# A change to a kernel

A Trainium2 kernel in raw Bass. Each change is traced through the code before it is run; then its result is given, and at the end why.

## The inputs

From the reference program:

~~~python
kernel_name = 'mk_conv_attn_hybrid_d2_conv_nchw256_r4_36733f'
~~~

The reference program's inputs, by name, type and shape:

~~~text
x: float32 [32, 64, 16, 16]
L0_conv_w1: float32 [576, 64]
L0_conv_b1: float32 [576]
L0_conv_w2: float32 [576, 64]
L0_conv_b2: float32 [576]
L0_conv_bias: float32 [64]
L1_attn_rotations: float32 [1, 64, 4, 4]
L1_attn_norm1_g: float32 [64]
L1_attn_norm1_b: float32 [64]
L1_attn_q_w: float32 [64, 64]
L1_attn_kv_w: float32 [64, 128]
L1_attn_norm2_g: float32 [64]
L1_attn_norm2_b: float32 [64]
L1_attn_fc1_w: float32 [64, 256]
L1_attn_fc1_b: float32 [256]
L1_attn_fc2_w: float32 [256, 64]
L1_attn_fc2_b: float32 [64]
L1_ffn_router_w: float32 [8, 64]
L1_ffn_w1: float32 [8, 682, 64]
L1_ffn_w2: float32 [8, 64, 682]
L1_ffn_w3: float32 [8, 682, 64]
~~~

## The kernel

This version passes the check below. Parts that the changes do not touch are left out, as marked.

~~~python
from contextlib import ExitStack
import concourse.bass as bass
from concourse import mybir
from concourse.bass import ds
P = 128
B, C, HH, WW = 32, 64, 16, 16
N = HH * WW
T = B * N
GB = 4
NG = B // GB
GT = GB * N
NJ = GT // P
HASHES, BUCKETS = 4, 8
M = HASHES * BUCKETS
HEADS = 8
DH = C // HEADS
DFF = 4 * C
NE = 8
HID = 682
CH = (HID + P - 1) // P
# ... lines 21 to 33 stand in the diff
ACT = mybir.ActivationFunctionType
F32 = mybir.dt.float32
U32 = mybir.dt.uint32
AX = mybir.AxisListType
CONSTS = dict(ident=P, pair_mean=P, before=P, ones=P, descend=BUCKETS, head_of=HEADS, v_mask=2 * C,
              v_heads=2 * HEADS, region=NE * NJ, scan_keep=NE * (NJ + 1), k_rows=T // MT, tile_no=1, tile_at=1,
              pad=2 * ROW, q_one=1, k_one=1)
SMALLS = dict(bias2=1, g1=1, b1=1, g2=1, b2=1, fc1_bias0=2, proj=C + M + 2 * C, fc1=DFF, fc2=2 * C, fc2_bias=C,
              router=NE)
def places_of(table):
    at, n = {}, 0
    for name, wide in table.items():
        at[name] = (n, n + wide)
        n += wide
    return at, n
CONST_AT, NCONST = places_of(CONSTS)
SMALL_AT, NSMALL = places_of(SMALLS)
def hybrid_block(nc, x, consts, smalls, weights, out):
    with ExitStack() as ctx:
        def sb(name, shape, dt=F32):
            return ctx.enter_context(nc.sbuf_tensor(name, shape, dt))
        def ps(name, shape, dt=F32):
            return ctx.enter_context(nc.psum_tensor(name, shape, dt))
        def sem(name):
            return ctx.enter_context(nc.semaphore(name))
        rows = nc.dram_tensor("expert_rows", (NE * REG + MT, ROW), F32).ap()
# ... lines 60 to 66 left out
        ident = const_of("ident")
        pair_mean = const_of("pair_mean")
        before = const_of("before")
# ... lines 70 to 124 left out
        n1t = sb("n1t", [C + 1, GT])
        qt = sb("qt", [C + 1, GT])
# ... lines 127 to 149 left out
        t2_all = sb("t2_all", [P, NG, NJ, C])
# ... lines 151 to 157 left out
        pk = sb("pk", [P, 2, NJ])
# ... lines 159 to 161 left out
        prest = sb("prest", [P, NJ, NE])
        gsum = sb("gsum", [P, NJ])
        grec = sb("grec", [P, NJ])
        picked = sb("picked", [P, NE, NJ + 1])
        passed = sb("passed", [P, NE, NJ + 1])
        posall = sb("posall", [P, NE, NJ])
        posk = sb("posk", [P, 2, NE, NJ])
# ... lines 169 to 175 stand in the diff
        tiles_end = sb("tiles_end", [P, NE])
        adjust = sb("adjust", [P, NE])
        past = sb("past", [P, NE])
        past_a = sb("past_a", [P, NE])
        n_past = sb("n_past", [P, 1])
        a_past = sb("a_past", [P, 1])
        pad_row = sb("pad_row", [P, NE], U32)
        tile_expert = sb("tile_expert", [P, 1], U32)
        tile_row = sb("tile_row", [P, 1], U32)
# ... lines 185 to 192 stand in the diff
        og = sb("og", [P, 2, 2 * N])
        bk0 = ps("bk0", [P, 512])
        bk12 = ps("bk12", [P, 2, 512])
        bk34 = ps("bk34", [P, 2, 512])
        bk56 = ps("bk56", [P, 2, 512])
        bk7 = ps("bk7", [P, 512])
        bk5, bk6 = bk56[:, 0, :], bk56[:, 1, :]
        t_ps = bk0[:, :]
        gmean_ps = bk0[:, 0:2]
        gvar_ps = bk0[:, 8:10]
        rot_ps = bk5[:, 0:256]
        pool_ps = bk5[:, 256:256 + C + 1]
        poolt_ps = bk5[0:C + 2, 384:512]
        av_ps = bk5[:, 0:4 * (C + HEADS)].rearrange("p (j c) -> p j c", j=4)
        k_ps = bk34[0:C + 1, 0, 0:P]
        v_ps = bk34[:, 0, 256:512].rearrange("p (b c) -> p b c", b=GB)
        fc1_ps = [bk7[:, :], bk6]
# ... lines 210 to 215 stand in the diff
        setup_ready = sem("setup_ready")
        proj_ready = sem("proj_ready")
        pe_setup = sem("pe_setup")
        dve_setup = sem("dve_setup")
        x_loaded = [sem(f"x_loaded{b}") for b in range(2)]
        x_used = sem("x_used")
        mean_ready = sem("mean_ready")
# ... lines 223 to 264 left out
        n2_turned = sem("n2_turned")
        n2t_ready = sem("n2t_ready")
        fc1_ready = sem("fc1_ready")
        hid_ready = sem("hid_ready")
        y_ready = sem("y_ready")
        t2_ready = sem("t2_ready")
        cent3_ready = sem("cent3_ready")
# ... lines 272 to 277 stand in the diff
        lsub_ready = sem("lsub_ready")
        lexp_ready = sem("lexp_ready")
        passed_ready = sem("passed_ready")
        pos_ready = sem("pos_ready")
        pos_counted = sem("pos_counted")
        sums_kept = sem("sums_kept")
        scattered = sem("scattered")
        a_step, b_step, c_step, d_step = sem("a_step"), sem("b_step"), sem("c_step"), sem("d_step")
        counted = sem("counted")
        sched_step = sem("sched_step")
        pads_ready = sem("pads_ready")
        sched_ready = sem("sched_ready")
        pads_written = sem("pads_written")
        xin_loaded = [sem(f"xin_loaded{b}") for b in range(SLOTS)]
        w_loaded = [sem(f"w_loaded{b}") for b in range(SLOTS)]
        y_scattered = [sem(f"y_scattered{b}") for b in range(SLOTS)]
        xt_turned = sem("xt_turned")
        xs_ready = sem("xs_ready")
        h1_ready = sem("h1_ready")
        h3_ready = sem("h3_ready")
# ... lines 298 to 303 stand in the diff
        t3_ready = sem("t3_ready")
        o_turned = sem("o_turned")
        og_ready = sem("og_ready")
        out_stored = [sem(f"out_stored{b}") for b in range(2)]
        x_groups = x.rearrange("b c h w -> (b c) (h w)").rearrange("(g s p) n -> g p s n", g=NG, s=2)
        out_groups = out.rearrange("b c h w -> (b c) (h w)").rearrange("(g s p) n -> g p s n", g=NG, s=2)
        block = ctx.enter_context(nc.Block())
        def write_pad(queue, row):
            queue.dma_start(rows[ds(row, MT), :].rearrange("(h p) w -> p h w", h=2), pad).then_inc(pads_written, 16)
        @block.sync
        def _(sp):
            def load_x(a):
                sp.dma_start(xg[:, a % 2, :, :, :].rearrange("p s h w -> p s (h w)"), x_groups[a])\
                    .then_inc(x_loaded[a % 2], 16)
            load_x(0)
            sp.dma_start(const[:, :], consts).then_inc(consts_loaded, 16)
            sp.dma_start(small[:, :], smalls).then_inc(smalls_loaded, 16)
            load_x(1)
            for a in range(2, NG):
                sp.wait_ge(x_used, a - 1)
                load_x(a)
            sp.wait_ge(pads_ready, 1)
            write_pad(sp, NE * REG)
# ... lines 327 to 333 stand in the diff
            def load_rows(t):
                wait(sp, y_scattered[t % SLOTS], 32 * (t // SLOTS))
                row = sp.value_load(tile_row[t:t + 1, 0:1], min_val=0, max_val=NE * REG)
                sp.dma_start(xin[:, t % SLOTS, :, :], rows[ds(row, MT), :].rearrange("(h p) w -> p h w", h=2))\
                    .then_inc(xin_loaded[t % SLOTS], 16)
            sp.wait_ge(sched_ready, 1)
            load_weights(0)
            load_weights(1)
            sp.wait_ge(pads_written, 16 * (NE + 1))
            sp.wait_ge(scattered, NG * 2 * NJ * 16)
            load_rows(0)
            load_rows(1)
            for t in range(2, NT):
                load_weights(t)
                load_rows(t)
            for b in range(SLOTS):
                sp.wait_ge(y_scattered[b], 32 * ((NT - b + SLOTS - 1) // SLOTS))
            res_v = results.rearrange("(k i j p) c -> i k p j c", k=2, i=NG, p=P)
            for i in range(NG):
                wait(sp, t3_sum, i - 1)
                for k in range(2):
                    sp.dma_start(res[:, i % 2, k, :, :], res_v[i, k]).then_inc(res_loaded[i % 2], 16)
        @block.gpsimd
        def _(pool):
            g = nc.gpsimd
            g.memset(q_aug[:, :], 0.0)
            g.memset(k_aug[:, :], 0.0)
            g.memset(c_mhalf[:, :], -0.5)
            g.memset(xpad[:, :, :, :], 0.0)
            g.memset(hsum[:, :, :, :], 0.0)
# ... lines 364 to 370 stand in the diff
                g.tensor_copy(vblk[:, b, :, C:C + HEADS], v_heads)
            g.tensor_copy(diag_g1[:, C:C + 1], small_of("b1", C))
            g.tensor_tensor(diag_g1[:, 0:C], ident[0:C, 0:C], g1.broadcast_to([C, C]), ALU.mult)
            rot = proj[:, C:C + M].rearrange("c (h n) -> c h n", h=HASHES)
            g.tensor_scalar(rot[:, :, BUCKETS // 2:], rot[:, :, 0:BUCKETS // 2], -1.0, None, ALU.mult)\
                .then_inc(setup_ready, 1)
            def group_rstd(a):
# ... lines 378 to 386 left out
            def token_sum(b):
                pool.wait_ge(tok_ready, b + 1)
                wait(pool, x2t_ready, b)
                g.tensor_tensor(u_tok[:, :, :], tok[:, :, :], fc2_bias.unsqueeze(1).broadcast_to([P, NJ, C]),
                                ALU.add).then_inc(tok_used, 1)
            def unit_sum(b):
                pool.wait_ge(tok_used, b + 1)
                pool.wait_ge(u_ready, b + 1)
                g.tensor_tensor(u_tok[:, :, :], u_tok[:, :, :], u[:, :, :], ALU.add).then_inc(ut_ready, 1)
            def residual(b):
                pool.wait_ge(att_read, 2 * b + 2)
                pool.wait_ge(ut_ready, b + 1)
                wait(pool, t2_ready, b)
# ... lines 400 to 406 stand in the diff
                for m in range(first, first + n):
# ... lines 408 to 414 stand in the diff
                run(late, scatter, 0, 3)
                run(b, unit_sum)
                run(a, group_rstd)
                run(late, scatter, 3, 7)
                run(c, late_rstd, 2)
                run(late, scatter, 10, 1)
# ... lines 421 to 426 stand in the diff
            for t in range(NT):
                pool.wait_ge(yout_ready, t + 1)
                pool.sem_inc(waited, 1)
                for h in range(2):
                    g.indirect_dma_start(
                        results[:, :],
                        bass.IndirectOffsetOnAxis(ap=xin[:, t % SLOTS, h, ROW - 1:ROW].bitcast(U32), axis=0),
                        yout[:, t % SLOTS, h, :], None, bounds_check=DUMP - 1, oob_is_err=False)\
                        .then_inc(y_scattered[t % SLOTS], 16)
        @block.tensor
        def _(pe):
            mm = nc.tensor.matmul
            turn = nc.tensor.transpose
            pe.wait_ge(setup_ready, 1)
            mm(bk12[0:C + 1, 0, 0:C + M + 2 * C], diag_g1[:, :], proj, start=True, stop=True)
            for a in range(2):
                last = mm(bk12[:, 1, a:a + 1], fc1_n[0:C, a * P:(a + 1) * P], b2, start=True, stop=True)
            last.then_inc(pe_setup, 1)
            pe.wait_ge(dve_setup, DVE_SETUP)
            def pair_means(a):
                wait(pe, n1t_ready, 2 * a)
                pe.wait_ge(mean_ready, a + 1)
                mm(gmean_ps, pair_mean, mv[:, :, 0], start=True, stop=True).then_inc(gmean_ready, 1)
            def pair_variances(a):
                pe.wait_ge(chvar_ready, a + 1)
                mm(gvar_ps, pair_mean, chvar[:, :], start=True, stop=True).then_inc(gvar_done, 1)
            def convolution(a, s):
                pe.wait_ge(conv_ready, a + 1)
                for f in range(2):
                    o = t_ps[:, (2 * s + f) * P:(2 * s + f + 1) * P]
                    h0 = f * HH // 2
                    mm(o, xres[:, s, h0:h0 + 8, :], ident, start=True, stop=False)
                    for dy in range(3):
                        last = mm(o, hsum[:, s, h0 + dy:h0 + dy + 8, :], ident, start=False, stop=dy == 2)
                if s == 1:
                    last.then_inc(t_ready, 1)
            def turn_n1(a):
                pe.wait_ge(n1_ready, a + 1)
                for h in range(2):
                    if h == 1:
                        pe.wait_ge(n1t_ready, 2 * a + 1)
                    for j in range(4):
                        last = turn(bk0[0:C + 1, j * P:(j + 1) * P], n1[:, 4 * h + j, :], ident)
                    last.then_inc(n1_turned, 1)
            def rotate(b):
                pe.wait_ge(n1t_ready, 2 * b + 2)
                wait(pe, att_read, 2 * b)
                for j in range(NJ):
                    last = mm(rot_ps[:, j * M:(j + 1) * M], n1t[:, j * P:(j + 1) * P], rot_aug[:, :],
                              start=True, stop=True)
                last.then_inc(rot_ready, 1)
            def queries(b):
                wait(pe, probt_ready, 4 * b)
                for h in range(2):
                    last = mm(bk34[0:C + 1, h, :], q_aug[:, :], n1t[:, h * 512:(h + 1) * 512], start=True, stop=True)
                last.then_inc(q_ready, 1)
            def bucket_sums(b):
                pe.wait_ge(onehot_ready, b + 1)
                oh_v = onehot[:, :, :].rearrange("p (j h) k -> p j (h k)", j=NJ)
                for m in range(GB):
                    for f in range(2):
                        j = 4 * (m // 2) + 2 * f + m % 2
                        last = mm(pool_ps[M * m:M * (m + 1), :], oh_v[:, j, :], n1[:, j, :],
                                  start=f == 0, stop=f == 1)
                last.then_inc(pool_ready, 1)
            def turn_pooled(b):
                pe.wait_ge(pooled_ready, b + 1)
                turn(poolt_ps, pooled[:, :], ident).then_inc(poolt_ready, 1)
            def keys_values(b):
                pe.wait_ge(pooledt_ready, b + 1)
                pe.wait_ge(qt_ready, b + 1)
                mm(k_ps, k_aug[:, :], pooled_t[:, :], start=True, stop=True)
                pe.wait_ge(rep_ready, b + 1)
                for m in range(GB):
                    last = mm(v_ps[:, m, :], pooled_rep[:, m, :, :].rearrange("c h m -> c (h m)"), v_aug[:, :],
                              start=True, stop=True)
                last.then_inc(kv_ready, 1)
            def scores(b, p):
                if p == 0:
                    pe.wait_ge(blk_ready, b + 1)
                if p == 1:
                    wait(pe, pos_ready, b - 1)
                if p >= 2:
                    pe.wait_ge(ssub_ready, 4 * b + p - 1)
                for bp in range(2):
                    j, m = 2 * p + bp, 2 * (p // 2) + bp
                    last = mm(bk12[:, p % 2, bp * 256:(bp + 1) * 256], qt[:, j * P:(j + 1) * P],
                              kblk[:, m, :, :].rearrange("c h m -> c (h m)"), start=True, stop=True)
                last.then_inc(s_ready, 1)
            def turn_prob(b, p):
                pe.wait_ge(prob_ready, 4 * b + p + 1)
                wait(pe, probt_ready, 4 * b + p - 1)
                for a in range(4):
                    last = turn(bk34[:, p % 2, a * P:(a + 1) * P], prob[:, p % 2, a, :], ident)
                last.then_inc(probt_turned, 1)
            def attend(b, p):
# ... lines 523 to 525 left out
                for bp in range(2):
                    m = 2 * (p // 2) + bp
                    for ch in range(2):
                        last = mm(av_ps[:, 2 * (p % 2) + bp, :], prob_t[:, p % 2, 2 * bp + ch, :],
                                  vblk[:, m, ch, :], start=ch == 0, stop=ch == 1)
                last.then_inc(av_ready, 1)
            def turn_n2(c):
                pe.wait_ge(n2_ready, c + 1)
                wait(pe, wt_ready, c)
                for q in range(NJ // 2):
                    last = turn(bk6[:, q * P:(q + 1) * P], n2[:, 2 * q:2 * q + 2, :].rearrange("p a c -> p (a c)"), ident)
                last.then_inc(n2_turned, 1)
            def fc1(c, a):
                pe.wait_ge(n2t_ready, c + 1)
                wait(pe, t2_ready, c)
                for par in range(2):
                    if a == 1:
                        pe.wait_ge(hid_ready, 4 * c + par + 1)
                    at = slice(par * C, (par + 1) * C)
                    mm(fc1_ps[par], fc1_s[at, a * P:(a + 1) * P], n2t[at, :], start=True, stop=True)\
                        .then_inc(fc1_ready, 1)
            def fc2(c):
                for par in range(2):
                    pe.wait_ge(hid_ready, 4 * c + 3 + par)
                    for q in range(NJ // 2):
                        for a in range(2):
                            last = mm(y_ps[:, 2 * q + par, :], hid[:, a, par, q * P:(q + 1) * P], fc2_s[:, a, :],
                                      start=a == 0, stop=a == 1)
                last.then_inc(y_ready, 1)
            def turn_wtok(c):
                pe.wait_ge(wtok_ready, c + 1)
                for q in range(NJ // 2):
                    last = turn(bk6[:, q * P:(q + 1) * P], wtok[:, 2 * q:2 * q + 2, :].rearrange("p a c -> p (a c)"), ident)
                last.then_inc(wt_turned, 1)
            def router(d):
                pe.wait_ge(wt_ready, d + 1)
                wait(pe, ssub_ready, min(4 * (d + 2), 4 * NG))
                for q in range(NJ // 2):
                    for par in range(2):
                        at = slice(par * C, (par + 1) * C)
                        last = mm(l_ps[:, par, q, :], wtok_t[at, q * P:(q + 1) * P], router_t[at, :],
                                  start=True, stop=True)
                last.then_inc(router_ready, 1)
            def places(d):
                pe.wait_ge(passed_ready, d + 1)
                mm(pos_ps, before, picked[:, :, 1:NJ + 1], start=True, stop=False)
                mm(pos_ps, ones, passed[:, :, 0:NJ], start=False, stop=True).then_inc(pos_counted, 1)
# ... lines 573 to 597 left out
                run(b, attend, 2)
                run(b, turn_prob, 3)
                run(b, attend, 3)
                run(c, turn_wtok)
                run(a, turn_n1)
            pipeline(iteration)
            pe.wait_ge(sums_kept, NG)
            mm(bk7[:, 0:NE], ones, picked[:, :, 0], start=True, stop=True).then_inc(counted, 1)
# ... lines 606 to 655 stand in the diff
                for a in range(4):
                    last = turn(bk12[:, i % 2, a * P:(a + 1) * P], t3[:, i % 2, 2 * a:2 * a + 2, :], ident)
                last.then_inc(o_turned, 1)
        @block.scalar
        def _(act):
            f = nc.scalar.activation
            def store_tokens(a):
                act.wait_ge(t_ready, a + 1)
                wait(act, tok_used, a)
                f(tok[:, :, :], t_ps.rearrange("p (j c) -> p j c", j=NJ), ACT.Copy).then_inc(tok_ready, 1)
# ... lines 666 to 668 left out
            def store_n1t(a, h):
                act.wait_ge(n1_turned, 2 * a + h + 1)
                f(n1t[:, h * 512:(h + 1) * 512], bk0[0:C + 1, :], ACT.Copy).then_inc(n1t_ready, 1)
            def store_queries(b):
                act.wait_ge(q_ready, b + 1)
                f(qt[:, :], bk34[0:C + 1, :, :].rearrange("c a n -> c (a n)"), ACT.Copy).then_inc(qt_ready, 1)
            def repeat_pooled(b):
                act.wait_ge(pooledt_ready, b + 1)
                for m in range(GB):
                    ins = f(pooled_rep[:, m, :, :],
                            pooled_t[0:C + 1, M * m:M * (m + 1)].unsqueeze(1).broadcast_to([C + 1, 4, M]), ACT.Copy)
                ins.then_inc(rep_ready, 1)
            def exponentials(b, p):
                act.wait_ge(ssub_ready, 4 * b + p + 1)
                wait(act, probt_turned, 4 * b + p - 1)
# ... lines 684 to 686 left out
            def store_prob(b, p):
                act.wait_ge(probt_turned, 4 * b + p + 1)
                wait(act, av_ready, 4 * b + p - 1)
                f(prob_t[:, p % 2, :, :].rearrange("p a n -> p (a n)"), bk34[:, p % 2, :], ACT.Copy)\
# ... lines 691 to 694 left out
            def store_n2t(c):
                act.wait_ge(n2_turned, c + 1)
                f(n2t[:, :], bk6, ACT.Copy).then_inc(n2t_ready, 1)
            def gelus(c, a):
                for par in range(2):
                    act.wait_ge(fc1_ready, 4 * c + 2 * a + par + 1)
                    wait(act, y_ready, c)
                    f(hid[:, a, par, :], fc1_ps[par], ACT.Gelu, bias=fc1_bias[:, a:a + 1]).then_inc(hid_ready, 1)
            def squares3(c):
                act.wait_ge(cent3_ready, c + 1)
                f(sq_c[:, :, :], cent_c[:, :, :], ACT.Square).then_inc(sq3_ready, 1)
            def store_wtok(c):
                act.wait_ge(wt_turned, c + 1)
                wait(act, router_ready, c)
# ... lines 709 to 715 stand in the diff
            def iteration(a=None, b=None, c=None, d=None, late=None):
                run(d, router_exp)
                run(b, store_queries)
                run(b, repeat_pooled)
                run(c, store_n2t)
                run(c, gelus, 0)
                run(c, gelus, 1)
# ... lines 723 to 735 left out
                run(a, store_n1t, 0)
                run(b, squares2)
                run(a, store_n1t, 1)
            pipeline(iteration)
            act.wait_ge(pads_ready, 1)
            for e in range(NE // 2, NE):
                write_pad(act, act.value_load(pad_row[0:1, e:e + 1], min_val=0, max_val=NE * REG - MT))
# ... lines 743 to 758 stand in the diff
                f(og[:, i % 2, :], bk12[:, i % 2, :], ACT.Copy).then_inc(og_ready, 1)
                act.wait_ge(og_ready, i + 1)
                act.dma_start(out_groups[i], og[:, i % 2, :].rearrange("p (s n) -> p s n", s=2))\
                    .then_inc(out_stored[i % 2], 16)
            for b in range(2):
                act.wait_ge(out_stored[b], 16 * (NG // 2))
        @block.vector
        def _(dve):
            v = nc.vector
            tt = v.tensor_tensor
            def wide(col, n):
                return col.unsqueeze(2).broadcast_to([col.shape[0], col.shape[1], n])
            dve.wait_ge(consts_loaded, 16)
            dve.wait_ge(smalls_loaded, 16)
            v.tensor_scalar(fc1_s[:, :], fc1_n, g2, None, ALU.mult).then_inc(dve_setup, 1)
            dve.wait_ge(pe_setup, 1)
            v.tensor_copy(q_aug[:, 0:C], bk12[0:C + 1, 0, 0:C])
            v.tensor_copy(q_aug[:, C:C + 1], const_of("q_one", C + 1))
            v.tensor_copy(rot_aug[:, :], bk12[0:C + 1, 0, C:C + M])
            v.tensor_copy(k_aug[0:C + 1, 0:C], bk12[0:C + 1, 0, C + M:2 * C + M])
            v.tensor_copy(k_aug[:, C:C + 1], const_of("k_one", C + 2))
            v.tensor_copy(v_aug[:, :], bk12[0:C + 1, 0, 2 * C + M:3 * C + M])
            tt(fc1_bias[:, :], bk12[:, 1, 0:2], fc1_bias0, ALU.add).then_inc(dve_setup, 1)
# ... lines 782 to 784 left out
            def chained(stage):
                def done(ins):
                    count[stage] += 1
                    ins.then_inc(step_sem[stage], 1)
# ... lines 789 to 798 left out
            def channel_variances(a):
# ... lines 800 to 802 left out
                done(tt(dmean[:, :], mv[:, :, 0], gmean_ps, ALU.subtract))
                done(tt(dmean2[:, :], dmean[:, :], dmean[:, :], ALU.mult))
                tt(chvar[:, :], dmean2[:, :], mv[:, :, 1], ALU.add).then_inc(chvar_ready, 1)
            def pair_statistics(a):
                done = chained("a")
                dve.wait_ge(gvar_done, a + 1)
                v.tensor_scalar(gvar[:, :], gvar_ps, EPS, None, ALU.add).then_inc(gvar_ready, 1)
                done(v.tensor_copy(gmean[:, :], gmean_ps))
            def row_sums(a):
                done = chained("a")
                dve.wait_ge(grstd_ready, a + 1)
                for s in range(2):
                    ins = v.tensor_scalar(xpad[:, s, 1:HH + 1, 1:WW + 1], xg[:, a % 2, s, :, :], gmean[:, s:s + 1],
                                          grstd[:, s:s + 1], ALU.subtract, ALU.mult)
                done(ins)
                inner = xpad[:, :, 1:HH + 1, :]
                hin = hsum[:, :, 1:HH + 1, :]
                tt(hin, inner[:, :, :, 0:WW], inner[:, :, :, 1:WW + 1], ALU.add)
                for s in range(2):
                    ins = v.scalar_tensor_tensor(out=xres[:, s, :, :], in0=xg[:, a % 2, s, :, :], scalar=bias2,
                                                 in1=xpad[:, s, 1:HH + 1, 1:WW + 1], op0=ALU.add, op1=ALU.add)
                ins.then_inc(x_used, 1)
                dve.wait_ge(x_used, a + 1)
                tt(hin, hin, inner[:, :, :, 2:WW + 2], ALU.add).then_inc(conv_ready, 1)
            def centre_tokens(done, src, ssum, cent, ready):
                done(v.tensor_reduce(ssum[:, :], src, AX.X, ALU.add))
                v.scalar_tensor_tensor(out=cent[:, :, :], in0=wide(ssum[:, :], C), scalar=-1.0 / C, in1=src,
                                       op0=ALU.mult, op1=ALU.add).then_inc(ready, 1)
# ... lines 831 to 833 left out
            def variance1(a):
                done = chained("a")
                dve.wait_ge(sq1_ready, a + 1)
                done(v.tensor_reduce(ssq_a[:, :], sq_a[:, :, :], AX.X, ALU.add))
                v.tensor_scalar(v64[:, :], ssq_a[:, :], 1.0 / C, None, ALU.mult)
                done(v.tensor_scalar(vare_a[:, 0, :], ssq_a[:, :], 1.0 / C, EPS, ALU.mult, ALU.add))
                done(v.reciprocal(vrec[:, :], vare_a[:, 0, :]))
                done(tt(uvar[:, :], v64[:, :], vrec[:, :], ALU.mult))
                v.tensor_scalar(vare_a[:, 1, :], uvar[:, :], EPS, None, ALU.add).then_inc(vare1_ready, 1)
            def normalise1(a):
                done = chained("a")
                dve.wait_ge(rr_ready, a + 1)
                done(tt(r12[:, :], rr[:, 0, :], rr[:, 1, :], ALU.mult))
                tt(n1[:, :, 0:C], cent_a[:, :, :], wide(r12[:, :], C), ALU.mult).then_inc(n1_ready, 1)
            def normalise0(b):
                wait(dve, ut_ready, b)
                tt(u[:, :, :], cent_a[:, :, :], wide(rr[:, 0, :], C), ALU.mult).then_inc(u_ready, 1)
            def buckets(b):
# ... lines 852 to 855 left out
                done(tt(beq[:, :, :], rot, wide(bmax[:, :], BUCKETS), ALU.is_equal))
                rank = descend.unsqueeze(1).broadcast_to([P, NJ * HASHES, BUCKETS])
                done(tt(beq[:, :, :], beq[:, :, :], rank, ALU.mult))
                done(v.tensor_reduce(bfirst[:, :], beq[:, :, :], AX.X, ALU.max))
                tt(onehot[:, :, :], beq[:, :, :], wide(bfirst[:, :], BUCKETS), ALU.is_equal).then_inc(onehot_ready, 1)
            def bucket_means(b):
# ... lines 862 to 864 left out
                v.tensor_scalar(pooled[:, C + 1:C + 2], n_in, 1.0, MASKED, ALU.is_lt, ALU.mult)
                done(v.tensor_scalar(cnt[:, :], n_in, 1e-20, None, ALU.add))
                done(v.reciprocal(rcnt[:, :], cnt[:, :]))
                v.tensor_scalar(pooled[:, 0:C + 1], pool_ps, rcnt[:, 0:1], None, ALU.mult).then_inc(pooled_ready, 1)
# ... lines 869 to 871 left out
            def key_value_blocks(b):
                dve.wait_ge(kv_ready, b + 1)
                for m in range(GB):
                    tt(kblk[:, m, :, :], k_ps[:, M * m:M * (m + 1)].unsqueeze(1).broadcast_to([C + 1, HEADS, M]),
                       wide(head_of, M), ALU.mult)
                for ch in range(2):
                    ins = tt(vblk[:, :, ch, 0:C], v_ps,
                             v_mask[:, ch, :].unsqueeze(1).broadcast_to([P, GB, C]), ALU.mult)
                ins.then_inc(blk_ready, 1)
            def centre_scores(b, p):
                done = chained("b")
                dve.wait_ge(s_ready, 4 * b + p + 1)
                s_ps = bk12[:, p % 2, :].rearrange("p (h m) -> p h m", m=M)
                done(v.tensor_reduce(smax[:, p % 2, :], s_ps, AX.X, ALU.max))
                wait(dve, prob_ready, 4 * b + p - 1)
                tt(ssub[:, p % 2, :, :], s_ps, wide(smax[:, p % 2, :], M), ALU.subtract).then_inc(ssub_ready, 1)
            def attended(b, s):
# ... lines 889 to 892 left out
                r = rden[:, s, :, :].unsqueeze(3).broadcast_to([P, 4, HEADS, DH])
                if s == 0:
                    wait(dve, x2t_ready, b)
                tt(att[:, s, :, :].rearrange("p j (h d) -> p j h d", d=DH), o, r, ALU.mult).then_inc(att_read, 1)
            def centre2(b):
                done = chained("b")
                dve.wait_ge(att_read, 2 * b + 2)
                done(tt(x2[:, :, :].rearrange("p j c -> p (j c)"), u[:, :, :].rearrange("p j c -> p (j c)"),
                        att[:, :, :, :].rearrange("p s j c -> p (s j c)"), ALU.add))
                centre_tokens(done, x2[:, :, :], ssum_c, cent_c, cent2_ready)
            def variance_c(c, k, squares_ready):
                done = chained("c")
                dve.wait_ge(squares_ready, c + 1)
                done(v.tensor_reduce(ssq_c[:, :], sq_c[:, :, :], AX.X, ALU.add))
                v.tensor_scalar(vare_c[:, :], ssq_c[:, :], 1.0 / C, EPS, ALU.mult, ALU.add).then_inc(vare_c_ready, 1)
            def normalise2(c):
                dve.wait_ge(rc_ready, 2 * c + 1)
                tt(n2[:, :, :], cent_c[:, :, :], wide(rc[:, :], C), ALU.mult).then_inc(n2_ready, 1)
            def centre3(c):
# ... lines 912 to 914 left out
                tt(t2_all[:, c, :, :], x2t[:, :, :], y_ps, ALU.add).then_inc(t2_ready, 1)
                dve.wait_ge(t2_ready, c + 1)
                centre_tokens(done, t2_all[:, c, :, :], ssum_c, cent_c, cent3_ready)
            def normalise3(c):
                dve.wait_ge(rc_ready, 2 * c + 2)
                wait(dve, wt_turned, c)
                wait(dve, row_copied, c)
                tt(wtok[:, :, :], cent_c[:, :, :], wide(rc[:, :], C), ALU.mult).then_inc(wtok_ready, 1)
            def centre_logits(d):
# ... lines 924 to 926 left out
                for par in range(2):
                    ins = v.tensor_reduce(lmax[:, :].rearrange(by_par, a=2)[:, par, :], l_ps[:, par, :, :], AX.X, ALU.max)
                done(ins)
                for par in range(2):
                    ins = tt(lsub[:, :, :].rearrange("p (q a) e -> p a q e", a=2)[:, par, :, :], l_ps[:, par, :, :],
                             wide(lmax[:, :].rearrange(by_par, a=2)[:, par, :], NE), ALU.subtract)
                ins.then_inc(lsub_ready, 1)
            def picks(d, half):
                done = chained("d")
                order = descend.unsqueeze(1).broadcast_to([P, NJ, NE])
                def pick(src, k):
                    done(v.tensor_reduce(pk[:, k, :], src, AX.X, ALU.max))
                    done(tt(peq[:, :, :], src, wide(pk[:, k, :], NE), ALU.is_equal))
                    done(tt(peq[:, :, :], peq[:, :, :], order, ALU.mult))
                    done(v.tensor_reduce(pfirst[:, :], peq[:, :, :], AX.X, ALU.max))
                    done(tt(oh[:, k, :, :], peq[:, :, :], wide(pfirst[:, :], NE), ALU.is_equal))
                if half == 0:
                    dve.wait_ge(lexp_ready, d + 1)
                    done(v.tensor_reduce(lden[:, :], lexp[:, :, :], AX.X, ALU.add))
                    done(v.reciprocal(lrec[:, :], lden[:, :]))
                    done(tt(pr[:, :, :], lexp[:, :, :], wide(lrec[:, :], NE), ALU.mult))
                    pick(pr[:, :, :], 0)
                    done(v.scalar_tensor_tensor(out=prest[:, :, :], in0=oh[:, 0, :, :], scalar=-2.0,
                                                in1=pr[:, :, :], op0=ALU.mult, op1=ALU.add))
                    return
                pick(prest[:, :, :], 1)
                by_e = "p j e -> p e j"
                tt(picked[:, :, 1:NJ + 1], oh[:, 0, :, :].rearrange(by_e), oh[:, 1, :, :].rearrange(by_e), ALU.add)
                done(tt(gsum[:, :], pk[:, 0, :], pk[:, 1, :], ALU.add))
                flat9 = "p e j -> p (e j)"
                v.tensor_tensor_scan(passed[:, :, :].rearrange(flat9), scan_keep,
                                     picked[:, :, :].rearrange(flat9), 0.0, ALU.mult, ALU.add)\
# ... lines 959 to 966 stand in the diff
                dve.wait_ge(pos_counted, d + 1)
                v.tensor_copy(picked[:, :, 0], passed[:, :, NJ]).then_inc(sums_kept, 1)
                done(tt(posall[:, :, :], pos_ps, region, ALU.add))
                for k in range(2):
                    ins = tt(posk[:, k, :, :], posall[:, :, :], oh[:, k, :, :].rearrange(by_e), ALU.mult)
                done(ins)
                for k in range(2):
                    ins = v.tensor_reduce(posf[:, k, :], posk[:, k, :, :].rearrange("p e j -> p j e"), AX.X, ALU.add)
                done(ins)
# ... lines 976 to 1007 left out
            def step_done(ins):
                nonlocal n
                n += 1
                ins.then_inc(sched_step, 1)
                dve.wait_ge(sched_step, n)
            dve.wait_ge(counted, 1)
            step_done(v.tensor_copy(cnt8[:, :], bk7[:, 0:NE]))
            tt(pad_row[:, :], cnt8[:, :], region[:, :, 0], ALU.add).then_inc(pads_ready, 1)
            nk = T // MT
            step_done(tt(over[:, :, :], wide(cnt8[:, :], nk), k_rows.unsqueeze(1).broadcast_to([P, NE, nk]), ALU.is_gt))
            step_done(v.tensor_reduce(tiles[:, :], over[:, :, :], AX.X, ALU.add))
            v.tensor_scalar(adjust[:, :], tiles[:, :], -float(MT), float(REG), ALU.mult, ALU.add)
            step_done(v.tensor_tensor_scan(tiles_end[:, :], ones[:, 0:NE], tiles[:, :], 0.0, ALU.mult, ALU.add))
            step_done(v.tensor_scalar(past[:, :], tiles_end[:, :], tile_no, None, ALU.is_le))
            step_done(tt(past_a[:, :], past[:, :], adjust[:, :], ALU.mult))
            v.tensor_reduce(n_past[:, :], past[:, :], AX.X, ALU.add)
            step_done(v.tensor_reduce(a_past[:, :], past_a[:, :], AX.X, ALU.add))
            v.tensor_scalar(tile_expert[:, :], n_past[:, :], float(NE - 1), None, ALU.min)
            v.tensor_scalar(tile_row[:, :], a_past[:, :], tile_at, float(NE * REG), ALU.add, ALU.min)\
                .then_inc(sched_ready, 1)
            def gated(t, q):
# ... lines 1029 to 1047 stand in the diff
                dve.wait_ge(res_loaded[i % 2], 32 * (i // 2 + 1))
                wait(dve, o_turned, i - 1)
                tt(t3[:, i % 2, :, :], res[:, i % 2, 0, :, :], res[:, i % 2, 1, :, :], ALU.add).then_inc(t3_sum, 1)
                dve.wait_ge(t3_sum, i + 1)
                tt(t3[:, i % 2, :, :], t3[:, i % 2, :, :], t2_all[:, i, :, :], ALU.add).then_inc(t3_ready, 1)
DVE_SETUP = 2
def wait(engine, semaphore, value):
    if value > 0:
        engine.wait_ge(semaphore, value)
def run(group, step, *args):
    if group is not None:
        step(group, *args)
def pipeline(iteration):
    for i in range(NG + 3):
        stages = dict(a=i, b=i - 1, c=i - 2, d=i - 3, late=i - 4)
        iteration(**{k: n for k, n in stages.items() if 0 <= n < NG})
def constants():
# ... lines 1065 to 1068 left out
    t = {name: np.zeros((P, wide), np.float32) for name, wide in CONSTS.items()}
    t["ident"][:] = p == n
# ... lines 1071 to 1080 left out
    t["k_rows"][:] = np.arange(T // MT) * MT
    t["tile_no"][:] = p
    t["tile_at"][:] = p * MT
    pad = np.zeros((P, 2, ROW), np.float32)
    pad[:, :, ROW - 1] = np.full((P, 2), DUMP, np.uint32).view(np.float32)
# ... lines 1086 to 1089 left out
def packed_smalls(inputs):
    import numpy as np
    t = {name: np.zeros((P, wide), np.float32) for name, wide in SMALLS.items()}
# ... lines 1093 to 1101 left out
    t["fc1_bias0"][:] = np.asarray(inputs["L1_attn_fc1_b"]).reshape(2, P).T
# ... lines 1103 to 1108 left out
    t["fc2_bias"][:] = np.broadcast_to(np.asarray(inputs["L1_attn_fc2_b"])[None, :], (P, C))
    t["router"][:] = twice(np.asarray(inputs["L1_ffn_router_w"]).T)
    return np.concatenate([t[name] for name in SMALLS], axis=1)
def packed_weights(inputs):
# ... lines 1113 to 1118 left out
    w[:, :, W2_AT:] = w2.reshape(NE, CH, P, C).transpose(0, 2, 1, 3).reshape(NE, P, CH * C)
# ... lines 1120 to 1133 left out
~~~

## The check

Each version is built for the chip and then run in the instruction-level simulator with its race detector on. The run must end, and the outputs must be finite and agree with the reference within bounds. A version can fail by a data race, a semaphore race, a deadlock, NaN or inf, wrong values, a read of memory that it has not written, or a refusal by the build. The simulator fills memory that was never written with NaN and refuses most reads of bytes that still belong to an earlier tile.

## Change 1, to the kernel above

~~~diff
--- before.py
+++ after.py
@@ -21,13 +21,13 @@
 MT = 256
 REG = T + MT
 NT = (2 * T + NE * (MT - 1)) // MT
-ROW = C + 2
+ROW = 2 * C + 2
+ROW_SLOTS = 3
 DUMP = 2 * T
 WROW = 2 * CH * P + CH * C
 W2_AT = CH * P
 NU = CH // 2
 SLOTS = 4
-UNITS = 6
 EPS = 1e-5
 MASKED = -1e30
 ALU = mybir.AluOpType
@@ -169,7 +169,7 @@
         posf = sb("posf", [P, 2, NJ])
         pos = sb("pos", [P, NG, 2, NJ], U32)
         wtok = sb("wtok", [P, NJ, C])
-        srow = sb("srow", [P, NG, 2, NJ, ROW])
+        srow = sb("srow", [P, ROW_SLOTS, 2, NJ, ROW])
         cnt8 = sb("cnt8", [P, NE])
         over = sb("over", [P, NE, T // MT])
         tiles = sb("tiles", [P, NE])
@@ -185,8 +185,10 @@
         xin = sb("xin", [P, SLOTS, 2, ROW])
         wbuf = sb("wbuf", [P, SLOTS, CH * P + CH * C])
         xs = sb("xs", [P, 2, MT])
-        silu = sb("silu", [P, 2, 512])
-        units = sb("units", [P, UNITS, 512])
+        silu = sb("silu", [P, NU, 512])
+        units = sb("units", [P, 2, NU, 512])
+        ysb = sb("ysb", [P, 2, MT])
+        ysum = sb("ysum", [P, 2, 2, C])
         yout = sb("yout", [P, SLOTS, 2, C])
         res = sb("res", [P, 2, 2, NJ, C])
         t3 = sb("t3", [P, 2, NJ, C])
@@ -210,6 +212,10 @@
         y_ps = bk7[:, :].rearrange("p (j c) -> p j c", j=NJ)
         l_ps = bk12[:, :, 0:NJ // 2 * NE].rearrange("p a (q e) -> p a q e", e=NE)
         pos_ps = bk12[:, 1, 0:NE * NJ].rearrange("p (e j) -> p e j", e=NE)
+        h1_ps = [bk12[:, 0, :], bk12[:, 1, :], bk34[:, 0, :]]
+        h3_ps = [bk34[:, 1, :], bk56[:, 0, :], bk56[:, 1, :]]
+        xt_ps = h1_ps[0][:, 0:MT]
+        yt_banks = [bk0, bk7]
         waited = sem("waited")
         consts_loaded = sem("consts_loaded")
         smalls_loaded = sem("smalls_loaded")
@@ -272,6 +278,7 @@
         sq3_ready = sem("sq3_ready")
         wtok_ready = sem("wtok_ready")
         row_copied = sem("row_copied")
+        dest_ready = sem("dest_ready")
         wt_turned = sem("wt_turned")
         wt_ready = sem("wt_ready")
         router_ready = sem("router_ready")
@@ -298,6 +305,9 @@
         silu_ready = sem("silu_ready")
         unit_ready = sem("unit_ready")
         down_done = sem("down_done")
+        ysb_ready = sem("ysb_ready")
+        y_turned = sem("y_turned")
+        ysum_ready = sem("ysum_ready")
         yout_ready = sem("yout_ready")
         res_loaded = [sem(f"res_loaded{b}") for b in range(2)]
         t3_sum = sem("t3_sum")
@@ -327,7 +337,7 @@
             for e in range(NE // 2):
                 write_pad(sp, sp.value_load(pad_row[0:1, e:e + 1], min_val=0, max_val=NE * REG - MT))
             def load_weights(t):
-                wait(sp, down_done, NU * (t - SLOTS + 1))
+                wait(sp, down_done, t - SLOTS + 1)
                 expert = sp.value_load(tile_expert[t:t + 1, 0:1], min_val=0, max_val=NE - 1)
                 sp.dma_start(wbuf[:, t % SLOTS, :], weights[ds(expert, 1)].rearrange("e p n -> (e p) n"))\
                     .then_inc(w_loaded[t % SLOTS], 16)
@@ -364,7 +374,6 @@
             g.memset(n1[:, :, C:C + 1], 1.0)
             g.memset(rr[:, :, :], 0.0)
             g.memset(picked[:, :, 0:1], 0.0)
-            g.iota(srow[:, :, :, :, ROW - 1].bitcast(U32), [[GT, NG], [T, 2], [P, NJ]], base=0, channel_multiplier=1)
             pool.wait_ge(consts_loaded, 16)
             pool.wait_ge(smalls_loaded, 16)
             for b in range(GB):
@@ -400,7 +409,12 @@
                 g.tensor_tensor(x2t[:, :, :].rearrange("p j c -> p (j c)"),
                                 u_tok[:, :, :].rearrange("p j c -> p (j c)"),
                                 att[:, :, :, :].rearrange("p s j c -> p (s j c)"), ALU.add).then_inc(x2t_ready, 1)
+            def row_destinations(d):
+                wait(pool, scattered, 2 * NJ * 16 * (d - ROW_SLOTS + 1))
+                g.iota(srow[:, d % ROW_SLOTS, :, :, ROW - 1].bitcast(U32), [[T, 2], [P, NJ]], base=d * GT,
+                       channel_multiplier=1).then_inc(dest_ready, 1)
             def scatter(d, first, n):
+                pool.wait_ge(dest_ready, d + 1)
                 pool.wait_ge(row_copied, d + 1)
                 pool.wait_ge(pos_ready, d + 1)
                 pool.sem_inc(waited, 1)
@@ -408,7 +422,7 @@
                     k, j = m % 2, m // 2
                     g.indirect_dma_start(
                         rows[0:NE * REG, :], bass.IndirectOffsetOnAxis(ap=pos[:, d, k, j:j + 1], axis=0),
-                        srow[:, d, k, j, :], None).then_inc(scattered, 16)
+                        srow[:, d % ROW_SLOTS, k, j, :], None).then_inc(scattered, 16)
             def iteration(a=None, b=None, c=None, d=None, late=None):
                 run(c, late_rstd, 1)
                 run(b, token_sum)
@@ -421,6 +435,7 @@
                 run(a, token_rstd)
                 run(late, scatter, 11, 5)
                 run(b, residual)
+                run(d, row_destinations)
             pipeline(iteration)
             for d in (NG - 1,):
                 scatter(d, 0, 2 * NJ)
@@ -606,50 +621,50 @@
             pe.wait_ge(sched_ready, 1)
             def turn_rows(t):
                 pe.wait_ge(xin_loaded[t % SLOTS], 16 * (t // SLOTS + 1))
-                wait(pe, xs_ready, t - 1)
+                wait(pe, silu_ready, NU * (t - 1) + 1)
                 for h in range(2):
-                    at = slice((t % 2) * MT + h * P, (t % 2) * MT + (h + 1) * P)
-                    turn(bk7[0:C, at], xin[:, t % SLOTS, h, 0:C], ident)
-                    last = mm(bk7[C:2 * C, at], xin[:, t % SLOTS, h, 0:C], ident, start=True, stop=True)
+                    last = turn(xt_ps[:, h * P:(h + 1) * P], xin[:, t % SLOTS, h, 0:2 * C], ident)
                 last.then_inc(xt_turned, 1)
             def up(t, q):
-                n = NU * t + q
                 if q == 0:
                     pe.wait_ge(xs_ready, t + 1)
                     pe.wait_ge(w_loaded[t % SLOTS], 16 * (t // SLOTS + 1))
-                wait(pe, silu_ready, n - 1)
-                wait(pe, unit_ready, n - 1)
+                wait(pe, unit_ready, NU * (t - 1) + q + 1)
                 for ch in range(2):
                     at = (2 * q + ch) * P
-                    for half, bank in ((0, bk12), (1, bk34)):
+                    for half, bank in ((0, h1_ps[q]), (1, h3_ps[q])):
                         part = slice(half * C, (half + 1) * C)
-                        last = mm(bank[:, n % 2, ch * MT:(ch + 1) * MT], wbuf[part, t % SLOTS, at:at + P],
+                        last = mm(bank[:, ch * MT:(ch + 1) * MT], wbuf[part, t % SLOTS, at:at + P],
                                   xs[part, t % 2, :], start=True, stop=True)
                         if ch == 1:
                             last.then_inc((h1_ready, h3_ready)[half], 1)
-            def down(t, q):
-                n = NU * t + q
-                if q == 0:
-                    wait(pe, yout_ready, t - 1)
-                pe.wait_ge(unit_ready, n + 1)
-                for ch in range(2):
-                    at = W2_AT + (2 * q + ch) * C
-                    for h in range(2):
-                        last = mm(bk56[:, t % 2, h * C:(h + 1) * C],
-                                  units[:, n % UNITS, ch * MT + h * P:ch * MT + (h + 1) * P],
-                                  wbuf[:, t % SLOTS, at:at + C], start=q == 0 and ch == 0 and h == 0,
-                                  stop=q == NU - 1 and ch == 1, skip_group_check=True)
+            def down(t):
+                wait(pe, yout_ready, t - 1)
+                pe.wait_ge(unit_ready, NU * (t + 1))
+                for q in range(NU):
+                    for ch in range(2):
+                        at = W2_AT + (2 * q + ch) * C
+                        last = mm(yt_banks[t % 2][ch * C:(ch + 1) * C, 0:MT], wbuf[:, t % SLOTS, at:at + C],
+                                  units[:, t % 2, q, ch * MT:(ch + 1) * MT], start=q == 0, stop=q == NU - 1)
                 last.then_inc(down_done, 1)
+            def turn_results(t):
+                pe.wait_ge(ysb_ready, t + 1)
+                for h in range(2):
+                    last = turn(yt_banks[t % 2][:, MT + h * P:MT + (h + 1) * P], ysb[:, t % 2, h * P:(h + 1) * P], ident)
+                last.then_inc(y_turned, 1)
             turn_rows(0)
             for t in range(NT):
                 for q in range(NU):
                     up(t, q)
-                    if t > 0:
-                        down(t - 1, q)
-                    if q == 0 and t + 1 < NT:
-                        turn_rows(t + 1)
-            for q in range(NU):
-                down(NT - 1, q)
+                if t + 1 < NT:
+                    turn_rows(t + 1)
+                if t > 1:
+                    turn_results(t - 2)
+                if t > 0:
+                    down(t - 1)
+            turn_results(NT - 2)
+            down(NT - 1)
+            turn_results(NT - 1)
             for i in range(NG):
                 pe.wait_ge(t3_ready, i + 1)
                 wait(pe, og_ready, i - 1)
@@ -709,7 +724,11 @@
                 f(wtok_t[:, :], bk6, ACT.Copy).then_inc(wt_ready, 1)
             def copy_rows(c):
                 act.wait_ge(wtok_ready, c + 1)
-                f(srow[:, c, :, :, 0:C], wtok[:, :, :].unsqueeze(1).broadcast_to([P, 2, NJ, C]), ACT.Copy).then_inc(row_copied, 1)
+                wait(act, scattered, 2 * NJ * 16 * (c - ROW_SLOTS + 1))
+                for k in range(2):
+                    ins = f(srow[:, c % ROW_SLOTS, k, :, 0:2 * C].rearrange("p j (a c) -> p j a c", a=2),
+                            wtok[:, :, :].unsqueeze(2).broadcast_to([P, NJ, 2, C]), ACT.Copy)
+                ins.then_inc(row_copied, 1)
             def router_exp(d):
                 act.wait_ge(lsub_ready, d + 1)
                 f(lexp[:, :, :], lsub[:, :, :], ACT.Exp).then_inc(lexp_ready, 1)
@@ -743,16 +762,23 @@
             def store_xs(t):
                 act.wait_ge(xt_turned, t + 1)
                 wait(act, h3_ready, NU * (t - 1))
-                f(xs[:, t % 2, :], bk7[:, (t % 2) * MT:(t % 2 + 1) * MT], ACT.Copy).then_inc(xs_ready, 1)
+                f(xs[:, t % 2, :], xt_ps, ACT.Copy).then_inc(xs_ready, 1)
+            def store_results(t):
+                act.wait_ge(down_done, t + 1)
+                wait(act, y_turned, t - 1)
+                f(ysb[:, t % 2, :], yt_banks[t % 2][:, 0:MT], ACT.Copy).then_inc(ysb_ready, 1)
             store_xs(0)
             for t in range(NT):
                 for q in range(NU):
                     n = NU * t + q
                     act.wait_ge(h1_ready, n + 1)
-                    wait(act, unit_ready, n - 1)
-                    f(silu[:, n % 2, :], bk12[:, n % 2, :], ACT.Silu).then_inc(silu_ready, 1)
-                    if q == 0 and t + 1 < NT:
-                        store_xs(t + 1)
+                    wait(act, unit_ready, n - NU + 1)
+                    f(silu[:, q, :], h1_ps[q], ACT.Silu).then_inc(silu_ready, 1)
+                if t + 1 < NT:
+                    store_xs(t + 1)
+                if t > 0:
+                    store_results(t - 1)
+            store_results(NT - 1)
             for i in range(NG):
                 act.wait_ge(o_turned, i + 1)
                 wait(act, out_stored[i % 2], 16 * (i // 2))
@@ -959,8 +985,9 @@
                     .then_inc(passed_ready, 1)
                 done(v.tensor_scalar(gsum[:, :], gsum[:, :], 1e-9, None, ALU.add))
                 done(v.reciprocal(grec[:, :], gsum[:, :]))
+                wait(dve, scattered, 2 * NJ * 16 * (d - ROW_SLOTS + 1))
                 for k in range(2):
-                    tt(srow[:, d, k, :, C], pk[:, k, :], grec[:, :], ALU.mult)
+                    tt(srow[:, d % ROW_SLOTS, k, :, 2 * C], pk[:, k, :], grec[:, :], ALU.mult)
             def row_places(d):
                 done = chained("d")
                 by_e = "p j e -> p e j"
@@ -1029,19 +1056,25 @@
                 n = NU * t + q
                 dve.wait_ge(silu_ready, n + 1)
                 dve.wait_ge(h3_ready, n + 1)
-                wait(dve, down_done, n - UNITS + 1)
-                tt(units[:, n % UNITS, :], bk34[:, n % 2, :], silu[:, n % 2, :], ALU.mult).then_inc(unit_ready, 1)
+                if q == 0:
+                    wait(dve, down_done, t - 1)
+                tt(units[:, t % 2, q, :], h3_ps[q], silu[:, q, :], ALU.mult).then_inc(unit_ready, 1)
             def gate_out(t):
-                dve.wait_ge(down_done, NU * (t + 1))
+                dve.wait_ge(y_turned, t + 1)
+                halves = yt_banks[t % 2][:, MT:2 * MT].rearrange("p (h a c) -> p h a c", h=2, a=2)
+                v.tensor_copy(ysum[:, t % 2, :, :], halves[:, :, 0, :]).then_inc(ysum_ready, 1)
+                dve.wait_ge(ysum_ready, 2 * t + 1)
+                tt(ysum[:, t % 2, :, :], halves[:, :, 1, :], ysum[:, t % 2, :, :], ALU.add).then_inc(ysum_ready, 1)
+                dve.wait_ge(ysum_ready, 2 * t + 2)
                 dve.wait_ge(xin_loaded[t % SLOTS], 16 * (t // SLOTS + 1))
                 wait(dve, y_scattered[t % SLOTS], 32 * (t // SLOTS))
-                tt(yout[:, t % SLOTS, :, :], bk56[:, t % 2, 0:2 * C].rearrange("p (h c) -> p h c", h=2),
-                   wide(xin[:, t % SLOTS, :, C], C), ALU.mult).then_inc(yout_ready, 1)
+                tt(yout[:, t % SLOTS, :, :], ysum[:, t % 2, :, :],
+                   wide(xin[:, t % SLOTS, :, 2 * C], C), ALU.mult).then_inc(yout_ready, 1)
             for t in range(NT):
                 for q in range(NU):
                     gated(t, q)
-                    if q == 0 and t > 1:
-                        gate_out(t - 2)
+                if t > 1:
+                    gate_out(t - 2)
             gate_out(NT - 2)
             gate_out(NT - 1)
             for i in range(NG):
~~~

### Trace

1. Hunks in order.
- Constants: `ROW` 66→130, `ROW_SLOTS = 3`, `UNITS` removed. This widens `pad`, `xin` and the DRAM `rows`.
- `srow`: 8 group slots→3.
- `silu` [P,3,512], `units` [P,2,3,512]; `ysb` and `ysum` are new.
- PSUM views: `h1_ps`, `h3_ps`, `xt_ps`, `yt_banks` (bk0, bk7).
- Semaphores: `dest_ready`, `ysb_ready`, `y_turned`, `ysum_ready`.
- SP: `load_weights` counts `down_done` per tile.
- Pool: one setup iota becomes `row_destinations(d)`, and scatter reads `srow[:, d % ROW_SLOTS...]`.
- PE: `turn_rows`, `up`, `down`, `turn_results` and a new loop.
- ACT: `copy_rows` writes 2C columns after a `scattered` wait; `store_results` is new.
- DVE: gate column 2C after a `scattered` wait; new `gated` and `gate_out`.

2. Sizes: T=8192, NG=8, GT=1024, NJ=8, CH=6, NU=3, NT=18424//256=71. SBUF bytes per partition: `srow` 33792→24960 (−8832); `silu` +2048; `units` 12288 both times; `ysb` +2048; `ysum` +1024; `xin` +2048; `pad` +512. The net is −1152, so space does not grow.

3. Are all 130 columns of a row written? `copy_rows` writes 0:128 (the token twice), DVE writes column 128 (`2 * C`), iota writes 129 (`ROW - 1`). Scatter waits `dest_ready`, `row_copied` and `pos_ready`, and the gate write precedes `row_places` of the same group on DVE. Iota base d*GT with [[T,2],[P,NJ]] and one per partition gives k*8192+1024d+128j+p, the earlier numbers.

4. Does the duplicated row suit the up projection? `turn` of `xin[..., 0:2C]` gives 128 partitions, channels twice, replacing the old second matmul. Halves 0 and 1 of `xs` then feed row tiles 0 and 64, whose outputs go to different banks: `h1_ps[q]` against `h3_ps[q]`, for example bk12 bank 0 and bk34 bank 1. The Trainium skill's PSUM page forbids different row tiles sharing a bank at once; here they do not.

5. Bank reuse for up. `xt_ps` is in `h1_ps[0]`. `turn_rows(t+1)` waits `silu_ready` 3t+1, so silu(t,0) has read it; `up(t+1,0)` waits `xs_ready` t+2, so the copy has read it. `up(t,q)` waits `unit_ready` 3(t-1)+q+1: t=0 none, t=1,q=0 gives 1, t=70,q=2 gives 210, which is unit (69,2). The unit read h3 and came after silu, so both banks are free.

6. Other slots. `silu[q]` waits `unit_ready` n-2, unit n-3 done. `units[t%2]` waits `down_done` t-1, so down(t-2) is done. `xs[t%2]` waits `h3_ready` 3(t-1), tile t-2 finished. Weights slot: `down_done` t-3, down(t-4) done. All agree.

7. `down`: outputs at partitions 0:64 and 64:128 of one bank, columns 0:256, each with its own `start=q == 0`. The zero region is bank × quadrants, so quadrants 0-1 and 2-3 do not disturb each other. `turn_results` writes columns 256:512 after `ysb_ready`, when accumulation is over and ACT has read. `gate_out` reads after `y_turned`; `down(t+2)` waits `yout_ready` t+1, which is gate_out(t). No two engines meet in bk0 or bk7.

8. `gate_out` operands: a copy from PSUM into `ysum`, then one PSUM input plus one SBUF input. The rule of at most one PSUM tensor input holds, and each same-engine read after write has an `ysum_ready` wait (2t+1, 2t+2).

9. Can the expert loop stall? Iteration t on PE: up(t), turn_rows(t+1), turn_results(t-2), down(t-1). turn_results(t-2) needs store_results(t-2), ACT iteration t-1, which needs down(t-2), PE iteration t-1. down(t-1) needs gate_out(t-3), DVE iteration t-1. gated(t,0) needs down(t-2). The last trip: turn_results(69), down(70) needs yout_ready 69 from gate_out(68) inside the loop, then gate_out(69), gate_out(70). No cycle.

10. Can the slot waits on `scattered` stall? `copy_rows(c)` is in iteration c+2 and needs group c-3, scattered by Pool in iteration c+1. `picks(d)` and `row_destinations(d)` run in iteration d+3, needing group d-3, scattered in iteration d+1. No backward dependency appears.

11. Does the `scattered` wait identify the DMAs it means? Each group issues 16 DMAs of +16, 256 in all, on one semaphore. For d=3, `row_destinations` waits `2 * NJ * 16 * (d - ROW_SLOTS + 1)` = 256, meaning group 0. In Pool iteration 6, `late`=2, so its four scatter calls have already issued groups 0, 1 and 2: up to 768 of increments are issued before the wait for 256. No Pool wait between these groups is on `scattered` until now.

12. Could something else force group 0 to be complete? The scatter waits are `dest_ready`, `row_copied`, `pos_ready`; none follows a DMA's completion for these first groups. `pool.sem_inc(waited, 1)` is an engine increment. Hence 256 can be composed of early engine increments from groups 1 and 2 while a group 0 DMA still reads `srow` slot 0. The Trainium skill's DMA page says this directly: a DMA's 16 comes as separate +1s from engines finishing independently, and two DMAs in flight sharing one semaphore let a wait pass too soon; it asks for one semaphore per in-flight slot. It also says same-queue DMAs are not ordered in completion.

13. Middle and last cases. d=5 waits 768 with 1280 issued; d=7 waits 1280 with 1792 issued. ACT `copy_rows(3)` waits 256 in its iteration 5, when Pool has group 0 issued and can be issuing group 1 in the same iteration. DVE `picks` in iteration 6 has the same form as Pool. The older waits avoid this: SP waits for the whole total `NG * 2 * NJ * 16`, and `y_scattered`, `xin_loaded`, `res_loaded` are one per slot. The partial waits are new, and no line closes them.

14. Weighing. Layout, banks, expert loop and space hold. The partial waits on `scattered` can be met by increments of later groups' DMAs; the ambiguous waits start at c=3 on ACT and d=3 on Pool and DVE, before the expert phase. The consequent overwrite of `srow` under a reading DMA is a possible data race, but the wait itself is what is ambiguous on any schedule that has later groups in flight. A semaphore race is expected first. The remaining chance of passing lies in the detector treating one Pool queue's completions as ordered.

Verdict before the run: it fails with a semaphore race (chance of passing: 17 in 100).

### Result

The version failed with a semaphore race.

~~~text
SemaphoreRace: Activation (I-7521) waits for semaphore $173 scattered >= 256, which can be met by Pool (I-2360) (incremented it to 16), Pool (I-2363) (incremented it to 32), Pool (I-2366) (incremented it to 48), Pool (I-2378) (incremented it to 64), Pool (I-2381) (incremented it to 80), Pool (I-2384) (incremented it to 96), Pool (I-2387) (incremented it to 112), Pool (I-2390) (incremented it to 128), Pool (I-2393) (incremented it to 144), Pool (I-2396) (incremented it to 160), Pool (I-2405) (incremented it to 176), Pool (I-2414) (incremented it to 192), Pool (I-2417) (incremented it to 208), Pool (I-2420) (incremented it to 224), Pool (I-2423) (incremented it to 240), Pool (I-2426) (incremented it to 256) and also by Pool (I-2443) (incremented it to 272), Pool (I-2446) (incremented it to 288), Pool (I-2449) (incremented it to 304), Pool (I-2461) (incremented it to 320), Pool (I-2464) (in
~~~

## Trying a fix

Steps 11 to 13 found this. The Activation wait for `scattered >= 256` is `copy_rows(3)`, wanting group 0; the Pool increments from 272 on belong to group 1, and the message is cut there. One count per `srow` slot mends the ACT, Pool and DVE waits alike.

~~~diff
--- before.py
+++ after.py
@@ -289,5 +289,5 @@
         pos_counted = sem("pos_counted")
         sums_kept = sem("sums_kept")
-        scattered = sem("scattered")
+        scattered = [sem(f"scattered{b}") for b in range(ROW_SLOTS)]
         a_step, b_step, c_step, d_step = sem("a_step"), sem("b_step"), sem("c_step"), sem("d_step")
         counted = sem("counted")
@@ -351,5 +351,6 @@
             load_weights(1)
             sp.wait_ge(pads_written, 16 * (NE + 1))
-            sp.wait_ge(scattered, NG * 2 * NJ * 16)
+            for b in range(ROW_SLOTS):
+                sp.wait_ge(scattered[b], 2 * NJ * 16 * ((NG - b + ROW_SLOTS - 1) // ROW_SLOTS))
             load_rows(0)
             load_rows(1)
@@ -411,5 +412,5 @@
                                 att[:, :, :, :].rearrange("p s j c -> p (s j c)"), ALU.add).then_inc(x2t_ready, 1)
             def row_destinations(d):
-                wait(pool, scattered, 2 * NJ * 16 * (d - ROW_SLOTS + 1))
+                wait(pool, scattered[d % ROW_SLOTS], 2 * NJ * 16 * (d // ROW_SLOTS))
                 g.iota(srow[:, d % ROW_SLOTS, :, :, ROW - 1].bitcast(U32), [[T, 2], [P, NJ]], base=d * GT,
                        channel_multiplier=1).then_inc(dest_ready, 1)
@@ -423,5 +424,5 @@
                     g.indirect_dma_start(
                         rows[0:NE * REG, :], bass.IndirectOffsetOnAxis(ap=pos[:, d, k, j:j + 1], axis=0),
-                        srow[:, d % ROW_SLOTS, k, j, :], None).then_inc(scattered, 16)
+                        srow[:, d % ROW_SLOTS, k, j, :], None).then_inc(scattered[d % ROW_SLOTS], 16)
             def iteration(a=None, b=None, c=None, d=None, late=None):
                 run(c, late_rstd, 1)
@@ -725,5 +726,5 @@
             def copy_rows(c):
                 act.wait_ge(wtok_ready, c + 1)
-                wait(act, scattered, 2 * NJ * 16 * (c - ROW_SLOTS + 1))
+                wait(act, scattered[c % ROW_SLOTS], 2 * NJ * 16 * (c // ROW_SLOTS))
                 for k in range(2):
                     ins = f(srow[:, c % ROW_SLOTS, k, :, 0:2 * C].rearrange("p j (a c) -> p j a c", a=2),
@@ -986,5 +987,5 @@
                 done(v.tensor_scalar(gsum[:, :], gsum[:, :], 1e-9, None, ALU.add))
                 done(v.reciprocal(grec[:, :], gsum[:, :]))
-                wait(dve, scattered, 2 * NJ * 16 * (d - ROW_SLOTS + 1))
+                wait(dve, scattered[d % ROW_SLOTS], 2 * NJ * 16 * (d // ROW_SLOTS))
                 for k in range(2):
                     tt(srow[:, d % ROW_SLOTS, k, :, 2 * C], pk[:, k, :], grec[:, :], ALU.mult)
~~~

Group d waits for 256 times d // 3 on its slot. Its own scatters follow all three waits through `dest_ready`, `row_copied` and `pos_ready`, so no increment can stand in. SP waits for 768, 768 and 512, the full total of eight groups. Two more semaphores are allocated; the limit is probably not reached. The remaining risks are a left-out use of `scattered` and a fault in the rewritten expert loop that the first one hid. Chance of passing: 85 in 100.

The patched version passed the check.

The pass confirms one count per `srow` slot in the simulator; the patched version was not run on a chip. This cures the fault and gives up no part of the change, at the price of two semaphores. That "increments from 272 on belong to group 1" holds up to 512; any beyond would be group 2's. The order from the DVE wait to `pos_ready` rests on left-out lines. No hunk was tested alone.

## Why change 1 failed

By the checker's rule, an increment that a wait on a DMA semaphore does not count must be ordered after that wait or after the increments that it counts. Before the change `srow` had one slot per group, and the only printed wait on `scattered` was SP's for the whole total.

A chip can be harmed (not run): the Trainium skill's DMA page reports that two in-flight DMAs sharing a semaphore let a wait pass early. The slot could then be rewritten under a scatter still reading it.

The trace in hindsight. The forecast before the run was right. Steps 11 to 13 decided it, and they hold; step 13 placed ACT's `copy_rows(3)` in iteration 5 beside group 1, the wait that failed. The recounts hold: 24960 bytes for `srow`, net −1152, NT 71, 768 issued at d=3, 1280 at d=5, 1792 at d=7.

Step 3's order of the gate write before `row_places` rests on left-out lines. Step 14's doubt is settled: one Pool queue does not order these completions, since a DMA's packets may be spread over engines that nothing orders. The pass of the patched version supports the closures in steps 2 to 10 for the simulator.

To carry over. When a buffer is cut from one slot per group to a few reused slots, check that every increment which a partial wait on a DMA semaphore does not count, such as a later group's, is ordered after the wait or after the increments that it counts. One semaphore per slot gives this here, because a slot's next scatters follow the waits for its earlier ones.
